# A change to a kernel

A Trainium2 kernel in raw Bass. Each change is traced through the code before it is run; then its result is given, and at the end why.

## The inputs

The reference program's inputs, by name, type and shape:

~~~text
x: float32 [8, 112, 256]
ctx_1024: float32 [8, 375, 256]
g_xattn: float32 [2]
g_ffn: float32 [2]
L0_xattn_Wq: float32 [256, 256]
L0_xattn_Wkv: float32 [256, 512]
L0_xattn_Wp: float32 [256, 256]
L0_xattn_bp: float32 [256]
L0_xattn_ln_g: float32 [16]
L0_xattn_ln_b: float32 [16]
L0_ffn_weight: float32 [256, 256]
L0_ffn_aux_weight1: float32 [256, 256]
L0_ffn_aux_weight2: float32 [256, 256]
L0_ffn_bias: float32 [256]
L1_xattn_Wq1: float32 [256, 512]
L1_xattn_Wk1: float32 [256, 512]
L1_xattn_Wv1: float32 [256, 512]
L1_xattn_Wk2: float32 [256, 512]
L1_xattn_Wv2: float32 [256, 512]
L1_xattn_Wo: float32 [512, 256]
L1_xattn_bo: float32 [256]
L1_ffn_gate_w: float32 [8, 256]
L1_ffn_gate_up_proj: float32 [8, 2048, 256]
L1_ffn_down_proj: float32 [8, 256, 1024]
~~~

## The kernel

This version passes the check below. Parts that the changes do not touch are left out, as marked.

~~~python
import itertools
import numpy as np
import concourse.bass as bass
from concourse import mybir
from contextlib import ExitStack
F = mybir.dt.float32
FR = mybir.dt.float32r
I32 = mybir.dt.int32
U32 = mybir.dt.uint32
ALU = mybir.AluOpType
ACT = mybir.ActivationFunctionType
AX = mybir.AxisListType
NB, NQ, NC, D = 8, 112, 375, 256
# ... lines 14 to 22 left out
        self.entries, self.ordinal, self.total = [], {}, {}
    def put(self, stage, *i):
        self.total[stage] = self.total.get(stage, 0) + 1
# ... lines 26 to 32 left out
    def wait_ge(self, sem, value):
        if self.met[-1].get(sem.name, 0) < value:
            self.eng.wait_ge(sem, value)
            self.met[-1][sem.name] = value
def matmul3(e, out, a, b, start, stop):
    (ah, al), (bh, bl) = a, b
    e.matmul(out, ah, bh, start=start, stop=False)
    e.matmul(out, ah, bl, start=False, stop=False)
    return e.matmul(out, al, bh, start=False, stop=stop)
def f_(ap):
    return ap.bitcast(F)
NPAIR = NB * H1 // 2
LAST_A = 2 * NB - 1
SPLIT_FROM = 2
PAIRED = [(n, f) for n in range(NB, 2 * NB) for f in range(H1 // 2)]
NQUAD = NB * H0 // 4
# ... lines 49 to 52 left out
    if stage in ("wo", "f2"):
        return "res", i[0] % NB, 2 if stage == "f2" else 1 if i[0] < NB else 3
    if stage in ("kp", "v"):
# ... lines 56 to 58 left out
FIRST = ((-30, "stats0", 0), (-29.76, "rs0", 0), (-29, "wq"), (-24.69, "norm", 0, 0), (-25, "gain"),
# ... lines 60 to 64 left out
         (-1.2, "spq", 0), (-0.8, "spqc", 0), (-3.88, "rs0", 1), (-8, "kp", 1, 1, 0), (-7.0, "kp", 1, 1, 1),
         (-6.2, "kq", 1, 1), (-2.2, "kss", 1, 1), (-0.5, "norm", 1, 0), (1.36, "xt", 1, 0), (1.3, "xtc", 1, 0),
         (1.2, "kp", 1, 0, 0), (3.8, "kp", 1, 0, 1), (4.9, "kq", 1, 0), (6.4, "kss", 1, 0), (4.4, "ksc", 1, 1),
         (6.5, "spk", 1, 0), (6.86, "spkc", 1, 0), (9.2, "spk", 1, 1), (9.8, "spkc", 1, 1), (12.2, "ksc", 1, 0),
         (13, "qaff", 1), (14.6, "spk", 1, 2), (15.2, "spkc", 1, 2), (17.5, "spq", 1), (18.1, "spqc", 1))
PREP = ((-36, "cs"), (-32.63, "norm", 0), (-32.44, "kp", 1, 0), (-32.74, "xt", 0), (-30.56, "xtc", 0), (-29.47, "kp", 1, 1),
        (-28.27, "kq", 1), (-26.72, "kss", 1), (-26.6, "kp", 0, 0), (-23.9, "kp", 0, 1), (-22.7, "kq", 0),
        (-21.2, "kss", 0), (-21.16, "ksc", 1), (-18.4, "spk", 0), (-17.8, "spkc", 0), (-15.6, "spk", 1),
        (-15.1, "spkc", 1), (-14.9, "ksc", 0), (-13.74, "qaff"), (-9.86, "spq"), (-7.99, "spqc"), (-7.96, "spk", 2),
        (-6.44, "spkc", 2))
VALUES = ((-14.52, "v", 1, 0), (-13.63, "vc", 1), (-0.32, "v", 0, 0), (2.34, "v", 0, 1), (4.55, "vc", 0))
TAIL0 = ((28.92, "ob"), (31.1, "obT"), (30.86, "aw"), (33.11, "awT"), (33.66, "aT"), (42.94, "wo"),
         (44.11, "res", 1), (47.8, "stats", 1), (52.03, "norm", 1), (72.8, "xt", 1), (72.61, "xtc", 1), (75.4, "f2"),
         (77.43, "res", 2), (78.72, "rtanh"), (79, "radd"), (79.6, "stats", 2), (82.32, "norm", 2), (84.25, "xt", 2),
# ... lines 79 to 88 stand in the diff
         (23.31, "xtc", 3), (24.34, "rt0"), (23.91, "rt1"), (26.62, "rt2"), (28.05, "rt3"), (32.49, "rt4"),
         (33.31, "rt5"))
TAIL_LAST = ((1.58, "rv"), (4.84, "rb"), (6.92, "rbc"), (8.1, "aT"), (9.72, "wo"), (10.67, "res", 3),
# ... lines 92 to 97 stand in the diff
    TQ, TP, TL = 5.5, 6.4, 4.4
    T1 = TQ * NQUAD + 4
    def at(time, *entry):
        timed.append((time, len(timed), entry))
    for d, stage, *i in FIRST:
        at(d, stage, *i)
    for b in range(1, NB):
        at(-11 + 0.3 * b, "stats0", b)
    for b in range(NB):
        t = 4 * TQ * b
        for d, stage, *i in (PREP if b >= 2 else ()) + (VALUES if b >= 1 else ()) + TAIL0:
            at(t + d, stage, b, *i)
    for k, stage in enumerate(("ff0", "ff0c", "ff1", "ff1c", "ff2", "ff2c")):
        at((9.5, 11.7, 16.5, 19.7, 21.5, 24.7)[k], stage)
    for q in range(NQUAD):
        for d, stage in QUAD:
            at(TQ * q + d, stage, q)
# ... lines 115 to 121 stand in the diff
            at(pair_at[p] + d, stage, n, f)
        if f == H1 // 2 - 1:
# ... lines 124 to 133 stand in the diff
        order.put(*entry)
    return order
def expert_order():
    order = Order()
    put = order.put
# ... lines 139 to 182 left out
def build(nc, A, out):
    ctx = ExitStack()
    with ctx:
# ... lines 186 to 188 left out
        def s(name):
            if name not in sems:
                sems[name] = ctx.enter_context(nc.semaphore("s_" + name))
            return sems[name]
# ... lines 193 to 200 left out
        ps = ctx.enter_context(nc.psum_tensor("ps", [128, 8, 512], F))
# ... lines 202 to 211 left out
        w1n = ("Wq1", "Wk1", "Wv1", "Wk2", "Wv2")
        B = overlay(30720,
                    [("CT", 6000, F)] + [(n, 1024, F) for n in w1n] +
# ... lines 215 to 223 stand in the diff
        def tile(name, *shape):
            a = B[name][0:shape[0], :]
# ... lines 226 to 239 left out
        W1 = {n: tile(n, 128, 2, 512) for n in w1n}
        WO = tile("WO", 128, 4, 256)
        WR, WL = [B[f"WR{i}"] for i in range(3)], [B[f"WL{i}"] for i in range(3)]
        WH = [B[f"WH{i}"] for i in range(2)]
        WS, XGf = overlay(3584, [("WS", 3584, F)], [("XGf", 3584, FR)]).values()
        XTf, XTo = overlay(1792, [("XT", 1792, F)], [("XTo", 1536, FR)]).values()
        XT = XTf[:, :].rearrange("p (a b) -> p a b", a=2)
        def cols(o, a, b):
            return WS[:, o:o + a * b].rearrange("p (a b) -> p a b", a=a)
        Wq0, Wkv, Wp = cols(0, 2, 256), cols(512, 2, 512), cols(1536, 2, 256)
# ... lines 250 to 261 left out
        sq = sb("sq", [125, 2, 512])
# ... lines 263 to 266 left out
        rT, ob, aw, aT = S2[:, 512:960], S2[:, 512:960], S2[0:NQ, 1024:1536], S2[:, 1536:1984]
        FT, FC = (S2[:, o:o + 512].rearrange("p (a b) -> p a b", a=2) for o in (2048, 2560))
        tt = sb("tt", [NQ, 2, D])
        G, Bt = (S2[0:NQ, i * 256:(i + 1) * 256] for i in range(2))
        CS = [tile(f"CS{i}", 128, 2, 2, 376) for i in range(2)]
# ... lines 272 to 277 stand in the diff
        cnt = sb("cnt", [NQ, NE + 1], I32)
        dec = sb("dec", [NQ, NE])
        ebase = sb("ebase", [NQ, NE])
        base_ = sb("base", [NQ, 2, NE])
# ... lines 282 to 288 stand in the diff
                                              ("own", "rows_e", "rows_f", "rows_g", "own_i", "rows_i"))
        choice_i = sb("choice_i", [NQ, 2, NB], I32)
        own_far, token = sb("own_far", [128, NE]), sb("token", [128, 2, 3])
        Y2 = B["WR2"][0:NQ, 0:NB * 512].rearrange("p (c b d) -> p c b d", b=NB, c=2)
        Y7 = B["WR2"][0:NQ, NB * 512:NB * 768].rearrange("p (b d) -> p b d", b=NB)
        Y2f = B["WR1"][0:NQ, 0:NB * 512].rearrange("p (c b d) -> p c b d", b=NB, c=2)
        xs = nc.dram_tensor("xs", [NE * NT, ROW], F).ap()
        ys = nc.dram_tensor("ys", [ZERO_ROWS + NE * 3 * 128, D], F).ap()
# ... lines 297 to 312 left out
        order, moe = attention_order(), expert_order()
        o_ = order.n
# ... lines 315 to 326 left out
        def emptied(*entries):
            values = {}
            for entry in entries:
                k, n = bank_use[entry]
                values[k] = max(values.get(k, 0), n)
            return [(s(f"bank{k}"), v) for k, v in values.items()]
# ... lines 333 to 342 left out
        def scores_of(n):
            return pair(n, H1 // 2)
# ... lines 345 to 367 left out
        def tensor_attention(e, w):
# ... lines 369 to 373 left out
            for stage, *i in order.entries:
                keep_warm(e, w, stage, *i)
                if stage == "xt":
# ... lines 377 to 379 left out
                    w.wait_ge(s("norm"), o_("norm", b, r))
# ... lines 381 to 383 left out
                    t.then_inc(s("xt"), 1)
                elif stage == "kp":
                    b, p, z = i
                    bk = bank(stage, b, p, 0) if z else take(stage, b, p, 0)
                    if b < SPLIT_FROM:
# ... lines 389 to 395 stand in the diff
                        for sem_, v in emptied(("xt", b, 0)):
                            w.wait_ge(sem_, v)
                        for k in range(2):
                            t = e.matmul(ps[0:NQ, bk, 256:512], XT[:, k, b * NQ:(b + 1) * NQ], Wq0[:, k, :],
                                         start=(k == 0), stop=(k == 1))
                    else:
                        t = context0(e, ps[0:125, bk, z * 256:(z + 1) * 256], b, 2 if p == 0 else z, slice(0, 256))
                    if z:
                        t.then_inc(s("kp"), 1)
                elif stage == "v":
# ... lines 406 to 412 stand in the diff
                        t.then_inc(s("v"), 1)
                elif stage == "spk":
                    b, j = i
                    bk = take(stage, b, j)
                    w.wait_ge(s("ksc"), o_("ksc", b, 0 if j == 2 else 1))
# ... lines 418 to 423 left out
                elif stage == "spq":
                    b, = i
                    bk = take(stage, b)
                    w.wait_ge(s("qaff"), 3 * (b + 1))
# ... lines 428 to 498 left out
                elif stage == "ff2":
                    bk = take(stage)
                    w.wait_ge(s("in_FW"), 48)
                    for sem_, v in emptied(("ff1",)):
# ... lines 503 to 507 left out
                    t.then_inc(s(stage), 1)
# ... lines 509 to 550 stand in the diff
                    t.then_inc(s("v1"), 1)
                elif stage == "S":
# ... lines 553 to 560 left out
                    for sem_, v in emptied(("k1", b, f), ("q1", b)):
# ... lines 562 to 594 left out
                        for sem_, v in emptied(*(("v1", b, j) for j in range(4))):
# ... lines 596 to 620 left out
                elif stage == "awT":
                    n, = i
                    bk = take(stage, n)
                    for sem_, v in emptied(("obT", n)):
# ... lines 625 to 627 left out
                                        ident[0:NQ, 0:NQ])
                    t.then_inc(s("awT"), 1)
# ... lines 630 to 645 stand in the diff
                    bk = take(stage, b)
                    for sem_, v in emptied(("ff2",), ("xt", b, 1)):
                        w.wait_ge(sem_, v)
                    for k in range(2):
                        t = e.matmul(ps[0:NQ, bk, 0:256], XT[:, k, b * NQ:(b + 1) * NQ], FW[0][:, k, :],
                                     start=(k == 0), stop=(k == 1))
                    t.then_inc(s("f2"), 1)
                elif stage == "rt0":
# ... lines 654 to 656 left out
                    for sem_, v in emptied(("xt", b, 3)):
# ... lines 658 to 670 left out
        def tensor_experts(e, w):
# ... lines 672 to 678 left out
            for stage, *i in moe.entries:
# ... lines 680 to 709 left out
                elif stage == "down":
# ... lines 711 to 714 left out
                    for t_ in range(2):
                        if dc == 0 and x > 0:
                            w.wait_ge(s(f"yc{t_}"), x)
                        for c2 in range(2):
                            o, wo = c2 * 256 + t_ * 128, 4096 + (2 * dc + c2) * 256
# ... lines 720 to 816 left out
        def vector_attention(e, w):
            for stage, *i in order.entries:
# ... lines 819 to 826 left out
                elif stage == "gain":
                    w.wait_ge(s("in_g"), 16)
                    w.wait_ge(s("in_bt"), 16)
                    e.scalar_tensor_tensor(Bt, G, 4.0, Bt, ALU.mult, ALU.mult).then_inc(s("dve0"), 1)
                    w.wait_ge(s("dve0"), Q_SET + 1)
                    e.scalar_tensor_tensor(G, G, 4.0, G, ALU.mult, ALU.mult).then_inc(s("dve0"), 1)
                elif stage in ("cs", "cs1"):
                    n = context_split(stage, *i)
                    buf = CS[i[0] % 2]
# ... lines 836 to 844 stand in the diff
                    k = 2 * o_("stats", b, r)
                    w.wait_ge(s("radd"), radd_value(b, r))
                    e.bn_stats(st[:, b, :], X[:, b, :]).then_inc(s("stats"), 1)
                    w.wait_ge(s("stats"), k - 1)
                    e.bn_aggr(mv[:, b, :], st[:, b, :]).then_inc(s("stats"), 1)
                elif stage == "norm":
# ... lines 851 to 853 left out
                    else:
                        w.wait_ge(s("rstd"), 2 * o_("stats", b, r))
                    e.tensor_scalar(XN[:, b, 0:D], X[:, b, :], mv[:, b, 0:1], rstd[:, b:b + 1], ALU.subtract,
                                    ALU.mult).then_inc(s("norm"), 1)
                elif stage == "kss":
                    b, p = i
                    for sem_, v in emptied(("kp", b, p, 0)):
# ... lines 861 to 893 left out
                                    ALU.subtract).then_inc(bank_sem("k1", b, f), 1)
# ... lines 895 to 900 left out
                                           ALU.subtract).then_inc(bank_sem("q1", b), 1)
# ... lines 902 to 923 left out
                elif stage == "aT" and i[0] == LAST_A:
                    n, = i
                    w.wait_ge(s("wo"), n)
# ... lines 927 to 933 stand in the diff
                    b, = i
                    w.wait_ge(s("av0"), 4 * (b + 1))
# ... lines 936 to 938 left out
                elif stage == "aw":
                    b, = i
                    if b >= 1:
                        w.wait_ge(s("awT"), b)
# ... lines 943 to 946 left out
                    e.tensor_tensor(aw[:, 0:256].rearrange("p (h d) -> p h d", d=16), pv[:, :, 0:16],
                                    rd[:, :].unsqueeze(2).to_broadcast([NQ, 16, 16]),
                                    ALU.mult).then_inc(bank_sem("obT", b), 1)
                elif stage == "res":
# ... lines 951 to 957 left out
                    if r != 2:
                        w.wait_ge(s("act0"), 1)
                        for sem_, v in emptied(src):
                            w.wait_ge(sem_, v)
                        e.scalar_tensor_tensor(X[:, b, :], tt[:, b % 2, :], tg[0:NQ, gi:gi + 1], X[:, b, :],
                                               ALU.mult, ALU.add).then_inc(s("radd"), 1)
                elif stage == "radd":
                    b, = i
                    w.wait_ge(s("rtanh"), b + 1)
                    e.scalar_tensor_tensor(X[:, b, :], tt[:, b % 2, :], tg[0:NQ, 2:3], X[:, b, :],
                                           ALU.mult, ALU.add).then_inc(s("radd"), 1)
                elif stage == "split":
                    split_low(e, w, *i)
                elif stage in ("rt1", "rt2", "rt3", "rt4", "rt5"):
# ... lines 972 to 982 stand in the diff
            return radd_order.index((b, r)) + 1
        def keys_copy(e, w, b, j):
            w.wait_ge(s("spk"), o_("spk", b, j))
# ... lines 986 to 1008 left out
        def vector_route(e, w, stage, b):
# ... lines 1010 to 1041 left out
            else:
# ... lines 1043 to 1052 left out
                at = c + 18
# ... lines 1054 to 1070 left out
        def vector_experts(e, w):
# ... lines 1072 to 1081 left out
            for stage, *i in moe.entries:
# ... lines 1083 to 1122 left out
                elif stage == "far":
                    with e.If(count[NE] > 384):
                        w.met.append(dict(w.met[-1]))
                        for x in range(NE):
                            with e.If(count[x] > 384):
                                w.met.append(dict(w.met[-1]))
                                for c in range(6):
                                    cs = slice(c * 1024, (c + 1) * 1024)
# ... lines 1131 to 1157 left out
        def split_low(e, w, x, c):
            cs = slice(c * 1024, (c + 1) * 1024)
# ... lines 1160 to 1185 left out
        def scalar_attention(e, w):
            for stage, *i in order.entries:
                if stage == "xtc":
                    b, r = i
                    w.wait_ge(s("xt"), o_("xt", b, r))
                    e.activation(XT[:, :, b * NQ:(b + 1) * NQ],
# ... lines 1192 to 1198 stand in the diff
                    buf = CS[b % 2]
                    w.wait_ge(s("in_ct2"), 16)
                    w.wait_ge(s("pool0"), PAD_SET)
                    if stage == "cs" and b >= SPLIT_FROM + 2 or stage == "cs1" and b < 2:
                        last = b - 2 if stage == "cs" else NB - 2 + b
                        for p in range(2):
                            w.wait_ge(s("kp"), o_("kq", last, p))
                            w.wait_ge(s("v"), o_("vc", last, p))
                    elif stage == "cs1":
                        for f in range(4):
# ... lines 1209 to 1224 stand in the diff
                    w.wait_ge(s("kp"), o_("kq", b, p))
                    w.wait_ge(s("dve0"), PS_SET)
                    if b:
                        w.wait_ge(s("kss"), o_("kss", b - 1, p))
                        w.wait_ge(s("ksc"), o_("ksc", b - 1, p))
                    e.activation(sq[:, p, :], ps[0:125, bank("kp", b, p, 0), :], ACT.Square)
                    e.activation(kraw[:, p, :], ps[0:125, bank("kp", b, p, 0), :], ACT.Copy).then_inc(bank_sem("kp", b, p, 0), 1)
                elif stage == "vc":
                    b, p = i
                    w.wait_ge(s("v"), o_("vc", b, p))
# ... lines 1235 to 1300 left out
                                 ACT.Copy).then_inc(bank_sem("v1", b, j), 1)
                elif stage == "S":
# ... lines 1303 to 1307 left out
                    for z in range(2):
# ... lines 1309 to 1311 left out
                        e.activation(P[:, k, 0:487], ps[0:NQ, z, 0:487], ACT.Exp, bias=nm[:, k:k + 1],
                                     accum_out=rsum[:, k:k + 1] if i[0] < LAST_A else rsum_last[:, h:h + 1]).then_inc(
                                         s("prob"), 1)
                elif stage == "T":
                    pt_copy(e, w, *i, 0)
                elif stage == "rbc":
# ... lines 1318 to 1324 stand in the diff
                    if n < NB:
# ... lines 1326 to 1334 stand in the diff
                        w.wait_ge(sem_, v)
                    e.activation(tt[:, b % 2, :], tt[:, b % 2, :], ACT.Tanh).then_inc(s("rtanh"), 1)
                elif stage == "split":
                    if i[1] == 0:
                        w.wait_ge(s("v1"), order.total["v1"])
                    if i[1] >= 4:
                        w.wait_ge(s("scores"), scores_of(2 * NB - 2))
                    split_high(e, w, *i)
                elif stage == "rt1":
                    b, = i
# ... lines 1345 to 1350 stand in the diff
            e.activation(ve[:, 0:1], mhalf[0:NQ, 0:1], ACT.Silu)
            w.wait_ge(s("rt4"), NB)
            count = counts(e, w)
            for stage, *i in moe.entries:
                if stage == "split":
                    if i == [1, 0]:
                        w.wait_ge(s("scores"), scores_of(2 * NB - 1))
                        w.wait_ge(s("av"), scores_of(2 * NB - 1))
                    split_high(e, w, *i)
                elif stage == "xin":
                    x, = i
                    w.wait_ge(s("xin"), x + 1)
                    e.activation(XGT[:, x % 2, 0, :], ps[:, PAIRS[pair_use[(stage, x)] % 3][0], :],
                                 ACT.Copy).then_inc(s("xina"), 1)
# ... lines 1365 to 1394 left out
                elif stage == "far":
                    with e.If(count[NE] > 384):
                        w.met.append(dict(w.met[-1]))
                        for x in range(NE):
                            with e.If(count[x] > 384):
# ... lines 1400 to 1402 left out
                                for c in range(6):
                                    cs = slice(c * 1024, (c + 1) * 1024)
# ... lines 1405 to 1428 left out
        def split_high(e, w, x, c):
            cs = slice(c * 1024, (c + 1) * 1024)
# ... lines 1431 to 1451 left out
        def pool_attention(e, w):
            for stage, *i in order.entries:
# ... lines 1454 to 1477 left out
                elif stage == "qaff":
# ... lines 1479 to 1483 left out
                    e.memset(qn[:, :, 16:17], 0.0).then_inc(s("qaff"), 1)
                    e.tensor_tensor(qn[:, :, 0:16], qn[:, :, 0:16], g, ALU.mult).then_inc(s("qaff"), 1)
                    w.wait_ge(s("qaff"), 3 * b + 2)
                    e.tensor_tensor(qn[:, :, 0:16], qn[:, :, 0:16], be, ALU.add).then_inc(s("qaff"), 1)
                elif stage == "rconst":
                    e.iota(ebi[:, 0, :], pattern=[[NT, NE]], base=0, channel_multiplier=0).then_inc(s("rconst"), 1)
                    e.iota(ebi[:, 1, :], pattern=[[-1, NE]], base=NE, channel_multiplier=0).then_inc(s("rconst"), 1)
                    w.wait_ge(s("rconst"), 1)
                    e.tensor_copy(ebase[:, :], ebi[:, 0, :]).then_inc(s("rconst"), 1)
                    w.wait_ge(s("rconst"), 2)
                    e.tensor_copy(dec[:, :], ebi[:, 1, :]).then_inc(s("rconst"), 1)
                    w.wait_ge(s("rconst"), 3)
                    e.tensor_copy(base_[:, 0, :], ebase[:, :]).then_inc(s("rconst"), 1)
                    w.wait_ge(s("ksc"), order.total["ksc"])
                    e.memset(ones[:, :], 1.0).then_inc(s("rconst"), 1)
                    w.wait_ge(s("rconst"), 6)
# ... lines 1500 to 1507 stand in the diff
                    e.tensor_copy(XN[:, :, D + 1:ROW], choice_i[:, 0, :]).then_inc(s("rconst"), 1)
                    b = 0
                    for to, n in XN2s:
                        e.tensor_copy(to[:, :, D + 1:ROW], choice_i[:, 1, b:b + n]).then_inc(s("rconst"), 1)
                        b += n
                    e.iota(own_i[:, 0:NE - 1, :], pattern=[[384, NE - 1], [128, 3]], base=ZERO_ROWS,
# ... lines 1514 to 1522 stand in the diff
                    w.wait_ge(s("rinv"), p + 1)
                    for z in range(2):
                        k = 2 * (p % 2) + z
                        e.tensor_scalar(P[:, k, 0:487], P[:, k, 0:487], rinv[:, k:k + 1], None,
                                        ALU.mult).then_inc(s("psc"), 1)
                elif stage == "rt5":
                    b, = i
                    w.wait_ge(s("norm"), o_("norm", b, 3))
# ... lines 1531 to 1536 left out
        def rows_of(e, w, x):
            given, n = EX[:, x, :, 1], 4 * x
# ... lines 1539 to 1545 stand in the diff
                e.tensor_tensor(token[:, 1, :], token[:, 0, :], given, ALU.add).then_inc(s("rows"), 1)
                w.wait_ge(s("rows"), n + 2)
# ... lines 1548 to 1550 left out
            e.tensor_tensor(rows_f[:, x, :], rows_e[:, x, :], own[:, x, :], ALU.mult).then_inc(s("rows"), 1)
# ... lines 1552 to 1605 left out
        def sync_start(e, w):
            def pk(name):
                return A[name].rearrange("(k p) n -> p k n", p=128)
            e.dma_start(Wkv[:, :, :], pk("L0_xattn_Wkv")).then_inc(s("in_Wkv"), 16)
# ... lines 1610 to 1612 left out
            e.dma_start(CT[:, :, 375:750], pk("ctxT")[:, :, 375:750]).then_inc(s("in_ct1"), 16)
            e.dma_start(X[:, 2:NB, :], A["x"][2:NB].rearrange("b p d -> p b d")).then_inc(s("in_x"), 16)
            e.dma_start(CT[:, :, 750:3000], pk("ctxT")[:, :, 750:3000]).then_inc(s("in_ct2"), 16)
            e.dma_start(Wp[:, :, :], pk("L0_xattn_Wp")).then_inc(s("in_Wp"), 16)
            for k, n in enumerate(("L0_xattn_bp", "L0_ffn_bias", "L1_xattn_bo")):
                e.dma_start(bias[:, k, :], A[n].partition_broadcast(NQ)).then_inc(s("in_b"), 16)
# ... lines 1619 to 1626 stand in the diff
            w.wait_ge(s("sc0"), 8)
            dz = xs.rearrange("(p r) d -> p (r d)", p=128)
# ... lines 1629 to 1633 left out
        def sync_experts(e, w):
            for stage, *i in moe.entries:
                if stage == "load":
                    x, c = i
                    w.wait_ge(s("v1"), order.total["v1"])
                    if x == 1:
                        w.wait_ge(s("scores"), scores_of(2 * NB - 2))
                        w.wait_ge(s("av"), scores_of(2 * NB - 2))
                    if x == 2:
                        w.wait_ge(s("scores"), scores_of(2 * NB - 1))
                        w.wait_ge(s("wo"), order.total["wo"])
# ... lines 1645 to 1722 left out
        def _(e):
# ... lines 1724 to 1729 left out
        def _(e):
# ... lines 1731 to 1735 left out
        def _(e):
# ... lines 1737 to 1741 left out
        def _(e):
# ... lines 1743 to 1748 left out
        def _(e):
# ... lines 1750 to 1774 left out
~~~

## The check

Each version is built for the chip and then run in the instruction-level simulator with its race detector on. The run must end, and the outputs must be finite and agree with the reference within bounds. A version can fail by a data race, a semaphore race, a deadlock, NaN or inf, wrong values, a read of memory that it has not written, or a refusal by the build. The simulator fills memory that was never written with NaN and refuses most reads of bytes that still belong to an earlier tile.

## Change 1, to the kernel above

~~~diff
--- before.py
+++ after.py
@@ -79,10 +79,10 @@
          (84.68, "xtc", 2))
 PAIR = ((0.31, "S"), (3.2, "sc"), (9.1, "T"), (12.1, "V"))
 PAIR_LAST = ((-0.91, "S"), (4.41, "T"), (9.69, "V"))
-FIRST1 = ((-18, "cs1"), (-13.5, "k1", 0), (-11.6, "k1c", 0), (-11.5, "k1", 1), (-9.6, "k1c", 1), (-9.5, "k1", 2), (-7.6, "k1c", 2),
+FIRST1 = ((-13.6, "xs1"), (-18, "cs1"), (-13.5, "k1", 0), (-11.6, "k1c", 0), (-11.5, "k1", 1), (-9.6, "k1c", 1), (-9.5, "k1", 2), (-7.6, "k1c", 2),
           (-7.5, "k1", 3), (-5.31, "k1c", 3), (-5.1, "q1"), (-3.6, "q1c"), (-3.5, "v1", 0), (-1.6, "v1c", 0),
           (-1.5, "v1", 1), (-0.77, "v1c", 1), (-0.67, "v1", 2), (1.23, "v1c", 2), (7.6, "v1", 3), (10.67, "v1c", 3))
-PREP1 = ((-3, "cs1"), (0.8, "k1", 0), (3.12, "k1c", 0), (4.2, "k1", 1), (6.1, "k1c", 1), (6.96, "k1", 2), (8.25, "k1c", 2),
+PREP1 = ((0.5, "xs1"), (-3, "cs1"), (0.8, "k1", 0), (3.12, "k1c", 0), (4.2, "k1", 1), (6.1, "k1c", 1), (6.96, "k1", 2), (8.25, "k1c", 2),
          (10.6, "k1", 3), (12.5, "k1c", 3), (13.6, "q1"), (15.5, "q1c"), (16.2, "v1", 0), (18.1, "v1c", 0),
          (20, "v1", 1), (21.9, "v1c", 1), (21.85, "v1", 2), (23.25, "v1", 3), (23.75, "v1c", 2), (25.15, "v1c", 3))
 TAIL1 = ((12.96, "aT"), (14.41, "wo"), (16.12, "res", 3), (18.96, "stats", 3), (20.63, "norm", 3), (22.55, "xt", 3),
@@ -92,6 +92,9 @@
              (12.58, "stats", 3), (13.49, "norm", 3), (14.22, "xt", 3), (14.48, "xtc", 3), (15.77, "rt0"),
              (18.07, "rt1"), (19.41, "rt2"), (19.96, "rt3"), (22.21, "rt4"), (24.61, "rt5"))
 SPLIT = ((4.0, 0), (4.74, 1), (6.9, 2), (15.65, 3), (15.74, 4), (22.13, 5))
+WEIGHTS0 = ((6, "wkv", 0), (27, "wkv", 1), (140, "w2", 0), (150, "w2", 1))
+WEIGHTS1 = ((-17.5, "cs1", 1), (-16.5, "w1", 0, 0), (-16, "w1", 0, 1), (-15, "w1", 1, 0), (-14.5, "w1", 1, 1),
+            (-10, "w1", 2, 0), (-9, "w1", 2, 1), (27, "w1", 3, 0), (28, "w1", 3, 1))
 WARM = {("kp", 0, 1, 0): 36, ("spk", 0, 0): 26, ("spk", 0, 2): 24, ("xt", NB - 1, 3): 18, ("rt4", NB - 1): 26, ("xin", 0): 56}
 def attention_order():
     order, timed = Order(), []
@@ -115,7 +118,8 @@
     pair_at = [T1 + TP * p if p < NPAIR - 4 else T1 + TP * (NPAIR - 4) + TL * (p - NPAIR + 4) for p in range(NPAIR)]
     for b in range(NB):
         for d, stage, *i in PREP1 if b else FIRST1:
-            at(pair_at[4 * max(b - 1, 0)] + d, stage, b, *i)
+            if (stage, b) != ("cs1", 1):
+                at(pair_at[4 * max(b - 1, 0)] + d, stage, b, *i)
     for p, (n, f) in enumerate(PAIRED):
         last = n == 2 * NB - 1
         for d, stage in PAIR_LAST if last else PAIR:
@@ -124,10 +128,10 @@
             for d, stage, *i in TAIL_LAST if last else TAIL1:
                 at(pair_at[p] + d, stage, n if stage in ("rv", "rb", "rbc", "aT", "wo") else n - NB, *i)
     at(T1 + 5, "rconst")
-    at(6, "wkv", 0)
-    at(27, "wkv", 1)
-    at(140, "w2", 0)
-    at(150, "w2", 1)
+    for d, stage, *i in WEIGHTS0:
+        at(d, stage, *i)
+    for d, stage, *i in WEIGHTS1:
+        at(T1 + d, stage, *i)
     for d, c in SPLIT:
         at(pair_at[NPAIR - 4] + d, "split", 0, c)
     for _, _, entry in sorted(timed):
@@ -215,9 +219,11 @@
                     [("KT0", 1504, F), ("QA0", 448, F), ("QB0", 448, F), ("V00", 1536, F), ("ZT", 1032, F),
                      ("CS0", 1504, FR), ("_0", 1272, F), ("KN0", 2048, F), ("KN1", 2048, F), ("kraw", 1024, F), ("KT1", 1504, F),
                      ("QA1", 448, F), ("QB1", 448, F), ("V01", 1536, F), ("CS1", 1504, FR), ("_5", 272, F), ("WO", 1024, F)],
-                    [("_1", 9072, F), ("Wk2l", 1024, FR), ("Wv2l", 1024, FR), ("KK0", 3904, FR), ("QL0", 896, FR),
+                    [("Wq1a", 512, FR), ("Woa", 512, FR), ("_1", 1976, F), ("Wq1b", 512, FR), ("Wob", 512, FR),
+                     ("_2", 1976, F)] + [(n + "l", 1024, FR) for n in w1n] + [ ("KK0", 3904, FR), ("QL0", 896, FR),
                      ("_6", 1672, F), ("VV0", 2048, F), ("KK1", 3904, FR), ("QL1", 896, FR), ("VV1", 2048, F),
-                     ("XN2a", 1432, F), ("_7", 1504, F), ("XN2b", 272, F)],
+                     ("XN2a", 1432, F), ("_7", 1504, F), ("XN2b", 272, F),
+                     ("WOl", 1024, FR)],
                     [("WR0", 6144, F), ("_3", 6144, F), ("WR1", 6144, F), ("_4", 6144, F), ("WR2", 6144, F)],
                     [("WL0", 6144, FR), ("WH0", 6144, FR), ("WL1", 6144, FR), ("WH1", 6144, FR), ("WL2", 6144, FR)])
         S2, HTf = overlay(4096, [("S2", 4096, F)], [("HTf", 4096, FR)]).values()
@@ -272,6 +278,13 @@
         Wkvs = [t.rearrange("p (a b) -> p a b", a=2) for t in (HTf[:, 3072:4096], XGf[:, 512:1536])]
         W2s = [[t.rearrange("p (a b) -> p a b", a=2) for t in hl] for hl in
                ((XGf[:, 2560:3584], B["Wk2l"][:, :]), (HTf[:, 2048:3072], B["Wv2l"][:, :]))]
+        W1s = [[(W.rearrange("p a b -> p (a b)")[:, 512 * k:512 * k + 512], high[k], low[:, 512 * k:512 * k + 512])
+                for k in range(2)] for W, high, low in
+               ((W1["Wk1"], (XGf[:, 1024:1536], HTf[:, 0:512]), B["Wk1l"]),
+                (W1["Wv1"], (XGf[:, 0:512], XGf[:, 512:1024]), B["Wv1l"]),
+                (W1["Wq1"], (B["Wq1a"][:, :], B["Wq1b"][:, :]), B["Wq1l"]), (WO, (B["Woa"][:, :], B["Wob"][:, :]), B["WOl"]))]
+        XS = [HTf[:, 3072 + 448 * k:3520 + 448 * k].rearrange("p (v k n) -> p v k n", v=2, k=2) for k in range(2)]
+        aTs = HTf[:, 1536:1984], HTf[:, 992:1440]
         R = {n: sb("r_" + n, [NQ, NB, NE]) for n in ("p", "e1", "o1", "e2", "o2", "p2", "m", "t", "u")}
         r1 = {n: sb("q_" + n, [NQ, NB]) for n in ("mx", "z", "v1", "v2", "a", "b", "s1", "s2", "d")}
         i1, i2 = sb("i1", [NQ, NB], U32), sb("i2", [NQ, NB], U32)
@@ -282,7 +295,7 @@
         ebi = sb("ebi", [NQ, 2, NE], I32)
         tri, ones = sq[0:NQ, 0, 0:NQ], sq[0:NQ, 1, 0:NQ]
         XN2s = [(t[0:NQ, 0:k * ROW].rearrange("p (a b) -> p a b", a=k), k) for t, k in
-                ((B["XN2a"], 5), (B["XN2b"], 1), (S2[:, 3072:4096], 2))]
+                ((B["XN2a"], 5), (B["XN2b"], 1), (sq[:, 0, 112:512], 1), (sq[:, 1, 112:512], 1))]
         XN2 = [t[:, i, :] for t, k in XN2s for i in range(k)]
         EX = sb("EX", [128, NE, 3, 2])
         own, rows_e, rows_f, rows_g, own_i, rows_i = (sb(n, [128, NE, 3], I32 if n[-1] == "i" else F) for n in
@@ -389,7 +402,7 @@
                         w.wait_ge(s("in_ct0" if b < 1 else "in_ct1"), 16)
                         w.wait_ge(s("dve0"), KV_SET)
                     else:
-                        w.wait_ge(s("ws"), 1)
+                        w.wait_ge(s("ws"), split_of("wkv", 0))
                         w.wait_ge(s("cs"), context_split("cs", b))
                     if (p, z) == (0, 1):
                         w.wait_ge(s("dve0"), Q_SET)
@@ -406,7 +419,7 @@
                     b, p, z = i
                     bk = bank(stage, b, p, 0) if z else take(stage, b, p, 0)
                     if b >= SPLIT_FROM:
-                        w.wait_ge(s("ws"), 2)
+                        w.wait_ge(s("ws"), split_of("wkv", 1))
                         w.wait_ge(s("cs"), context_split("cs", b))
                     t = context0(e, ps[0:125, bk, z * 256:(z + 1) * 256], b, 2 if p else z, slice(256, 512))
                     if z or p:
@@ -509,42 +522,42 @@
                 elif stage == "k1":
                     b, f = i
                     bk = take(stage, b, f)
-                    xb = XT[:, :, b * NQ:(b + 1) * NQ]
-                    w.wait_ge(s("ws"), 4)
+                    w.wait_ge(s("ws"), split_of("w2", 1))
                     w.wait_ge(s("cs"), context_split("cs1", b))
                     for k in range(2):
                         matmul3(e, ps[:, bk, NQ:488], [W_[:, k, f * 128:(f + 1) * 128] for W_ in W2s[0]],
                                 [CS[b % 2][:, v, k, :] for v in range(2)], k == 0, k == 1)
-                    w.wait_ge(s("in_Wk1"), 16)
-                    for sem_, v in emptied(("xt", b, 2)):
-                        w.wait_ge(sem_, v)
+                    w.wait_ge(s("ws"), split_of("w1", 0, 1))
+                    w.wait_ge(s("xs1"), b + 1)
                     for k in range(2):
-                        t = e.matmul(ps[:, bk, 0:NQ], W1["Wk1"][:, k, f * 128:(f + 1) * 128], xb[:, k, :],
-                                     start=(k == 0), stop=(k == 1))
+                        t = matmul3(e, ps[:, bk, 0:NQ], [W_[:, f * 128:(f + 1) * 128] for W_ in W1s[0][k][1:]],
+                                    [XS[b % 2][:, v, k, :] for v in range(2)], k == 0, k == 1)
                     t.then_inc(s("k1"), 1)
                 elif stage == "q1":
                     b, = i
                     bk = take(stage, b)
-                    xb = XT[:, :, b * NQ:(b + 1) * NQ]
-                    w.wait_ge(s("in_Wq1"), 16)
+                    w.wait_ge(s("ws"), split_of("w1", 2, 1))
+                    w.wait_ge(s("xs1"), b + 1)
                     for f in range(4):
                         for k in range(2):
-                            t = e.matmul(ps[:, bk, f * NQ:(f + 1) * NQ], W1["Wq1"][:, k, f * 128:(f + 1) * 128],
-                                         xb[:, k, :], start=(k == 0), stop=(k == 1))
+                            t = matmul3(e, ps[:, bk, f * NQ:(f + 1) * NQ],
+                                        [W_[:, f * 128:(f + 1) * 128] for W_ in W1s[2][k][1:]],
+                                        [XS[b % 2][:, v, k, :] for v in range(2)], k == 0, k == 1)
                     t.then_inc(s("q1"), 1)
                 elif stage == "v1":
                     b, j = i
                     bk = take(stage, b, j)
                     if j == 0:
-                        w.wait_ge(s("in_Wv1"), 16)
+                        w.wait_ge(s("ws"), split_of("w1", 1, 1))
+                        w.wait_ge(s("xs1"), b + 1)
                     else:
-                        w.wait_ge(s("ws"), 4)
+                        w.wait_ge(s("ws"), split_of("w2", 1))
                         w.wait_ge(s("cs"), context_split("cs1", b))
                     off = (j - 1) * 125
                     for k in range(2):
                         if j == 0:
-                            t = e.matmul(ps[0:NQ, bk, :], XT[:, k, b * NQ:(b + 1) * NQ], W1["Wv1"][:, k, :],
-                                         start=(k == 0), stop=(k == 1))
+                            t = matmul3(e, ps[0:NQ, bk, :], [XS[b % 2][:, v, k, :] for v in range(2)],
+                                        W1s[1][k][1:], k == 0, k == 1)
                         else:
                             t = matmul3(e, ps[0:125, bk, :], [CS[b % 2][:, v, k, off:off + 125] for v in range(2)],
                                         [W_[:, k, :] for W_ in W2s[1]], k == 0, k == 1)
@@ -630,16 +643,20 @@
                 elif stage == "wo":
                     n, = i
                     bk = take(stage, n)
-                    nt, W = (2, Wp) if n < NB else (4, WO)
-                    w.wait_ge(s("in_Wp" if n < NB else "in_WO"), 16)
                     if n < NB:
+                        w.wait_ge(s("in_Wp"), 16)
                         for sem_, v in emptied(("awT", n)):
                             w.wait_ge(sem_, v)
+                        for g in range(2):
+                            t = e.matmul(ps[0:NQ, bk, 0:256], aT[:, g * NQ:(g + 1) * NQ], Wp[:, g, :],
+                                         start=(g == 0), stop=(g == 1))
                     else:
+                        w.wait_ge(s("ws"), split_of("w1", 3, 1))
                         w.wait_ge(s("aT1"), n - NB + 1)
-                    for g in range(nt):
-                        t = e.matmul(ps[0:NQ, bk, 0:256], aT[:, g * NQ:(g + 1) * NQ], W[:, g, :],
-                                     start=(g == 0), stop=(g == nt - 1))
+                        for g in range(4):
+                            cs = slice(256 * (g % 2), 256 * (g % 2) + 256)
+                            t = matmul3(e, ps[0:NQ, bk, 0:256], [a[:, g * NQ:(g + 1) * NQ] for a in aTs],
+                                        [W_[:, cs] for W_ in W1s[3][g // 2][1:]], g == 0, g == 3)
                     t.then_inc(s("wo"), 1)
                 elif stage == "f2":
                     b, = i
@@ -836,9 +853,14 @@
                     w.wait_ge(s("csa"), n)
                     e.tensor_tensor(buf[:, 1, :, 0:NC], CT[:, :, i[0] * NC:(i[0] + 1) * NC], f_(buf[:, 0, :, 0:NC]),
                                     ALU.subtract).then_inc(s("cs"), 1)
-                elif stage in ("wkv", "w2"):
-                    W, high, low, n = weights_split(stage, *i)
-                    w.wait_ge(s("wsa"), n)
+                elif stage == "xs1":
+                    b, = i
+                    w.wait_ge(s("xsa"), b + 1)
+                    e.tensor_tensor(XS[b % 2][:, 1, :, :], XT[:, :, b * NQ:(b + 1) * NQ], f_(XS[b % 2][:, 0, :, :]),
+                                    ALU.subtract).then_inc(s("xs1"), 1)
+                elif stage in ("wkv", "w2", "w1"):
+                    W, high, low = weights_split(stage, *i)
+                    w.wait_ge(s("wsa"), split_of(stage, *i))
                     e.tensor_tensor(low, W, f_(high), ALU.subtract).then_inc(s("ws"), 1)
                 elif stage == "stats":
                     b, r = i
@@ -927,7 +949,17 @@
                     w.wait_ge(s("av"), scores_of(n))
                     for sem_, v in emptied(("rb", n)):
                         w.wait_ge(sem_, v)
-                    e.tensor_tensor(aT[:, :], ps[:, 4, 0:4 * NQ], rT, ALU.mult).then_inc(s("aT1"), 1)
+                    e.tensor_tensor(rT, ps[:, 4, 0:4 * NQ], rT, ALU.mult).then_inc(s("aT_last"), 1)
+                    w.wait_ge(s("aT1a"), NB)
+                    e.tensor_tensor(aTs[1], rT, f_(aTs[0]), ALU.subtract).then_inc(s("aT1"), 1)
+                elif stage == "aT" and i[0] >= NB:
+                    n, = i
+                    if n == NB:
+                        w.wait_ge(s("awT"), NB)
+                    else:
+                        w.wait_ge(s("wo"), n)
+                    w.wait_ge(s("aT1a"), n - NB + 1)
+                    e.tensor_tensor(aTs[1], ps[:, 4, 0:4 * NQ], f_(aTs[0]), ALU.subtract).then_inc(s("aT1"), 1)
                 elif stage == "T":
                     pt_copy(e, w, *i, 1)
                 elif stage == "ob":
@@ -972,11 +1004,15 @@
                     vector_route(e, w, stage, *i)
         def context_split(stage, b):
             return b - SPLIT_FROM + 1 if stage == "cs" else NB - SPLIT_FROM + b + 1
-        def weights_split(stage, k):
+        def split_of(stage, *i):
+            return [x for x in order.entries if x[0] in ("wkv", "w2", "w1")].index((stage, *i)) + 1
+        def weights_split(stage, *i):
             if stage == "wkv":
-                cs = slice(256 * k, 256 * k + 256)
-                return Wkv[:, :, cs], Wkvs[0][:, :, cs], Wkvs[1][:, :, cs], k + 1
-            return W1["Wv2" if k else "Wk2"], *W2s[k], k + 3
+                cs = slice(256 * i[0], 256 * i[0] + 256)
+                return Wkv[:, :, cs], Wkvs[0][:, :, cs], Wkvs[1][:, :, cs]
+            if stage == "w2":
+                return W1["Wv2" if i[0] else "Wk2"], *W2s[i[0]]
+            return W1s[i[0]][i[1]]
         radd_order = [(x[1], x[2] if x[0] == "res" else 2) for x in order.entries
                       if x[0] == "radd" or x[0] == "res" and x[2] != 2]
         def radd_value(b, r):
@@ -1192,7 +1228,7 @@
                                  ps[:, bank("xt", b, r), 0:2 * NQ].rearrange("p (k n) -> p k n", k=2),
                                  ACT.Copy).then_inc(bank_sem("xt", b, r), 1)
                     if r == 3:
-                        w.wait_ge(s("rconst"), 12)
+                        w.wait_ge(s("rconst"), 13)
                         e.activation(XN2[b][:, 0:D], XN[:, b, 0:D], ACT.Copy).then_inc(s("xn2"), 1)
                 elif stage in ("cs", "cs1"):
                     b, = i
@@ -1209,16 +1245,34 @@
                             w.wait_ge(s("k1"), o_("k1", b - 2, f))
                             w.wait_ge(s("v1"), o_("v1", b - 2, f))
                     e.activation(buf[:, 0, :, 0:NC], CT[:, :, b * NC:(b + 1) * NC], ACT.Copy).then_inc(s("csa"), 1)
-                elif stage in ("wkv", "w2"):
-                    k, = i
-                    W, high, _, _ = weights_split(stage, k)
+                elif stage == "xs1":
+                    b, = i
+                    for sem_, v in emptied(("xt", b, 2)):
+                        w.wait_ge(sem_, v)
+                    if b < 2:
+                        context_weights_left(w)
+                    else:
+                        w.wait_ge(s("q1"), b - 1)
+                        for f in range(4):
+                            w.wait_ge(s("k1"), o_("k1", b - 2, f))
+                        w.wait_ge(s("v1"), o_("v1", b - 2, 0))
+                    e.activation(XS[b % 2][:, 0, :, :], XT[:, :, b * NQ:(b + 1) * NQ], ACT.Copy).then_inc(s("xsa"), 1)
+                elif stage in ("wkv", "w2", "w1"):
+                    W, high, _ = weights_split(stage, *i)
                     if stage == "wkv":
                         w.wait_ge(s("dve0"), KV_SET)
                         for b, p in itertools.product(range(SPLIT_FROM), range(2)):
-                            w.wait_ge(s("v" if k else "kp"), o_("vc" if k else "kq", b, p))
+                            w.wait_ge(s("v" if i[0] else "kp"), o_("vc" if i[0] else "kq", b, p))
+                    elif stage == "w2":
+                        w.wait_ge(s("in_W1"), 96)
+                        w.wait_ge(s("ff2"), 1)
                     else:
-                        w.wait_ge(s("in_Wv2" if k else "in_Wk2"), 16)
-                        w.wait_ge(s("ff2"), 1)
+                        w.wait_ge(s("in_W1"), 96)
+                        if i[0] < 2:
+                            context_weights_left(w)
+                            w.wait_ge(s("qaff"), 3 * NB)
+                        else:
+                            w.wait_ge(s("cs"), context_split("cs1", 1 if i[0] == 2 else 2))
                     e.activation(high, W, ACT.Copy).then_inc(s("wsa"), 1)
                 elif stage == "kq":
                     b, p = i
@@ -1318,7 +1372,7 @@
                     n, = i
                     w.wait_ge(s("rb"), 1)
                     e.activation(rT, ps[:, bank("rb", n), 0:4 * NQ], ACT.Copy).then_inc(bank_sem("rb", n), 1)
-                elif stage == "aT" and i[0] < LAST_A:
+                elif stage == "aT":
                     n, = i
                     if n >= 1:
                         w.wait_ge(s("wo"), n)
@@ -1326,9 +1380,12 @@
                         w.wait_ge(s("awT"), n + 1)
                         e.activation(aT[:, 0:2 * NQ], ps[:, bank("awT", n), 0:2 * NQ], ACT.Copy).then_inc(
                             bank_sem("awT", n), 1)
+                    elif n < LAST_A:
+                        w.wait_ge(s("av"), scores_of(n))
+                        e.activation(aTs[0], ps[:, 4, 0:4 * NQ], ACT.Copy).then_inc(s("aT1a"), 1)
                     else:
-                        w.wait_ge(s("av"), scores_of(n))
-                        e.activation(aT[:, :], ps[:, 4, 0:4 * NQ], ACT.Copy).then_inc(s("aT1"), 1)
+                        w.wait_ge(s("aT_last"), 1)
+                        e.activation(aTs[0], rT, ACT.Copy).then_inc(s("aT1a"), 1)
                 elif stage == "rtanh":
                     b, = i
                     for sem_, v in emptied(("f2", b)):
@@ -1345,6 +1402,9 @@
                     for sem_, v in emptied(("rt0", b)):
                         w.wait_ge(sem_, v)
                     e.activation(R["u"][:, b, :], R["t"][:, b, :], ACT.Exp).then_inc(s("rexp"), 1)
+        def context_weights_left(w):
+            w.wait_ge(s("kp"), order.total["kq"])
+            w.wait_ge(s("v"), order.total["vc"])
         def scalar_experts(e, w):
             w.wait_ge(s("rstd"), 2 * order.total["stats"])
             w.wait_ge(s("norm"), order.total["norm"])
@@ -1500,8 +1560,6 @@
                     e.affine_select(out=tri[:, :], in_=ones[:, :], compare_op=ALU.is_ge, fill=0.0, base=-1,
                                     pattern=[[1, NQ]], channel_multiplier=-1).then_inc(s("rconst"), 1)
                     w.wait_ge(s("av0"), NQUAD)
-                    w.wait_ge(s("kp"), order.total["kq"])
-                    w.wait_ge(s("v"), order.total["vc"])
                     e.iota(choice_i[:, :, :], pattern=[[NT, 2], [1, NB]], base=1,
                            channel_multiplier=NB).then_inc(s("rconst"), 1)
                     w.wait_ge(s("rconst"), 8)
@@ -1514,9 +1572,9 @@
                            channel_multiplier=1).then_inc(s("rconst"), 1)
                     e.iota(own_i[:, NE - 1, :], pattern=[[128, 3]], base=ZERO_ROWS + 384 * (NE - 1) - LAST,
                            channel_multiplier=1).then_inc(s("rconst"), 1)
-                    w.wait_ge(s("rconst"), 14)
+                    w.wait_ge(s("rconst"), 15)
                     e.tensor_copy(own[:, :, :], own_i[:, :, :]).then_inc(s("rconst"), 1)
-                    w.wait_ge(s("rconst"), 15)
+                    w.wait_ge(s("rconst"), 16)
                     e.tensor_scalar(own_far[:, :], own[:, :, 2], -float(FAR), None, ALU.add).then_inc(s("rconst"), 1)
                 elif stage == "sc":
                     p = pair(*i)
@@ -1539,7 +1597,7 @@
             for k in (2 * (x % 2), 2 * (x % 2) + 1):
                 w.wait_ge(s(f"xg{k}"), 32 * (x // 2 + 1))
             w.wait_ge(s("xg4"), 32 * (x + 1))
-            w.wait_ge(s("rconst"), 16)
+            w.wait_ge(s("rconst"), 17)
             if x == NE - 1:
                 e.tensor_scalar(token[:, 0, :], given, float(NT), -float(NT), ALU.is_gt, ALU.mult).then_inc(s("rows"), 1)
                 w.wait_ge(s("rows"), n + 1)
@@ -1619,8 +1677,8 @@
             for k, n in enumerate(("L0_ffn_weight", "L0_ffn_aux_weight1", "L0_ffn_aux_weight2")):
                 e.dma_start(FW[k][:, :, :], pk(n)).then_inc(s("in_FW"), 16)
             for n in w1n:
-                e.dma_start(W1[n], pk("L1_xattn_" + n)).then_inc(s("in_" + n), 16)
-            e.dma_start(WO, pk("L1_xattn_Wo")).then_inc(s("in_WO"), 16)
+                e.dma_start(W1[n], pk("L1_xattn_" + n)).then_inc(s("in_W1"), 16)
+            e.dma_start(WO, pk("L1_xattn_Wo")).then_inc(s("in_W1"), 16)
             e.dma_start(GW[:, :, :], pk("gate_wT")).then_inc(s("in_GW"), 16)
         def sync_attention(e, w):
             w.wait_ge(s("dve0"), ZT_SET)
~~~

### Trace

1. Inventory, in diff order.
 - Order tables: `xs1` is added, `cs1` 1 moves to T1-17.5, and WEIGHTS1 adds eight `w1` entries.
 - Overlay B: Wq1a/b, Woa/b, five `...l` tiles and WOl.
 - W1s is defined over XGf/HTf and `B` tiles, XS and aTs over HTf; the last two tiles of XN2s move from S2 to `sq`.
 - Tensor: kp, v, k1, q1, v1 and wo use `split_of` values, and L1 matmuls become `matmul3`.
 - Vector: xs1, w1 and aT. Scalar: xs1, w1, aT and `context_weights_left`.
 - Pool: two waits dropped, rconst counts moved by one. Sync: six loads share `in_W1`.

2. Overlay sums, in 4-byte words.
 - List one: CT 0-6000, Wq1 6000, Wk1 7024, Wv1 8048, Wk2 9072, Wv2 10096, KT0 11120, ..., V01 26384-27920, CS1 27920-29424, WO 29696-30720.
 - List two: Wq1a 0-512, Woa 512-1024, pad to 3000, Wq1b 3000-3512, Wob 3512-4024, pad to 6000. Wq1l is at 6000, Wk1l at 7024, and so on to 11120. KK0 is at 11120, XN2b ends at 29696, and WOl is 29696-30720.
 - The total is exactly 30720, so the build has room. Each low tile lies on its own fp32 source, as Wk2l did.

3. Weight counts. Order is wkv0 (6), wkv1 (27), w2 (140, 150), w1 (163.5, 164, 165, 165.5, 170, 171, 207, 208) with T1 = 5.5*32+4 = 180. `split_of` gives 1 to 12; scalar raises `wsa` and vector raises `ws` in that order. `in_W1` reaches 6*16 = 96 and is only waited at 96, so no partial sum can satisfy it.

4. Is CT finished when Wq1a/Wq1b are written? They cover columns 0-512 of both halves, batches 0 and 1. `context_split("cs1", 1)` = 8, after both readers of batch 1. The direct tensor reads of batches 0 and 1 precede the kp/v counts that cs1 waits on. Woa/Wob cover columns 512-1024, batches 1 and 2, and wait for value 9. cs1 2 is at T1+22.6 and w1 3 at T1+27. The write side is ordered.

5. Other high halves. XGf[0:1536] held Wq0 and the Wkv low part; `context_weights_left` waits for all kp and v. HTf[0:512] held G and Bt; `w.wait_ge(s("qaff"), 3 * NB)` covers the printed readers. XS, 3072-3968, held the Wkv high part, covered for b<2 by the same helper. For b=2, q1>=1, all k1 of 0 and v1(0,0) free XS[0]; b=7 waits on batch 5 the same way. Vector follows `xsa`, and tensor follows `xs1`.

6. cs1 1 at 162.5: CS[1] last served b=7, whose values matmuls are at 156.34, earlier in the order. Its wait can be met, so no cycle appears.

7. aT for n=8: scalar writes aTs[0] after wo>=8, raises aT1a to 1; vector waits awT>=8 before covering part of `aw`, then raises aT1 to 1. For n=15, vector forms rT and raises aT_last, scalar copies and raises aT1a to 8, vector subtracts and raises aT1 to 8. The handshake alternates correctly. Bank 4 is read first by scalar, then by vector, for n=8 to 14, so the two reads do not collide.

8. rconst: four XN2 copies make counts 10 to 13, the two iotas 14 and 15, own 16, own_far 17. The printed waits 13, 15, 16 and 17 agree. The `sq` columns 112:512 are written after the ksc total, and tri/ones stay in columns 0:112. Dropping the kp/v waits fits leaving S2[3072:4096].

9. Who next writes Woa and Wob after they are filled? The third list is `[("WR0", 6144, F), ("_3", 6144, F), ("WR1", 6144, F), ...`, so WR0 is words 0-6144 and contains 512-1024 and 3512-4024. WL0 in the fourth list is the same range. The loads in `sync_experts` wait `w.wait_ge(s("v1"), order.total["v1"])` for every x; only x == 2 adds `w.wait_ge(s("wo"), order.total["wo"])`. That wait matched the old reader, since WO at 29696 lies in WR2.

10. Is x = 0 really WR0? The scalar split of expert 0 waits for v1 at chunk 0 and for scores of n=14 from chunk 4. WH0 chunk 4 is 6144+4096 = 10240 to 11264, and crosses KK0 at 11120, the even-n buffer. So expert 0 uses WR0/WH0. The DMA line itself is left out.

11. When does it land? v1(7,3) is at pair_at[24]+23.25, before pair_at[28]. `split 0 0` is at pair_at[28]+4.0 in the attention order, so chunk 0 must be loaded by then for the split to have data. The n=15 aT and wo come later: wo(15) needs aT1 = 8, which needs scalar's last aT, behind split entries 0 to 4 in scalar's queue. Tensor then reads `W1s[3][g // 2][1:]`, whose high half for g=0,1 is Woa and for g=2,3 is Wob.

12. Does anything printed order the load after wo? The v1 total says nothing about wo: wo of n=14 and 15 follow the last v1. The old wo read WO in WR2 and was safe from expert 0. The new wait in w1 3 orders only the write of Woa/Wob, never their last read. Sync's DMA into words 512-1024 and tensor's matmul3 reads are therefore unordered. The load of words 2048-4096 does the same to Wob. The low-part split by vector into WL0 lands there too.

13. Weighing: placement, counts and handshakes hold. The fault is the lifetime of Woa/Wob, now inside the expert 0 load area and guarded by the v1 total alone. The data would also be wrong for wo(15), but the unordered DMA write against matmul reads is met first with the detector on. The forecast is a data race on B words 512-1024.

Verdict before the run: it fails with a data race (chance of passing: 5 in 100).

### Result

The version read memory that it had not written, or went out of bounds.

~~~text
RuntimeError: Attempt to read data for sbuf tensor Woa (id: 40) accessed memory that's potentially conflicting with
  - WL0 (line 202, 
~~~

## Trying a fix

Steps 9 to 12 name it: the refused read is of Woa (id 40), and the cut message names WL0 (line 202), which shares its bytes. Expert 0 needs the wo total before loading, with its splits placed where that wait can be met.

~~~diff
--- before.py
+++ after.py
@@ -92,5 +92,5 @@
              (12.58, "stats", 3), (13.49, "norm", 3), (14.22, "xt", 3), (14.48, "xtc", 3), (15.77, "rt0"),
              (18.07, "rt1"), (19.41, "rt2"), (19.96, "rt3"), (22.21, "rt4"), (24.61, "rt5"))
-SPLIT = ((4.0, 0), (4.74, 1), (6.9, 2), (15.65, 3), (15.74, 4), (22.13, 5))
+SPLIT = ((38.5, 0), (38.6, 1), (38.7, 2), (38.8, 3), (38.9, 4), (39.0, 5))
 WEIGHTS0 = ((6, "wkv", 0), (27, "wkv", 1), (140, "w2", 0), (150, "w2", 1))
 WEIGHTS1 = ((-17.5, "cs1", 1), (-16.5, "w1", 0, 0), (-16, "w1", 0, 1), (-15, "w1", 1, 0), (-14.5, "w1", 1, 1),
@@ -1695,4 +1695,5 @@
                     x, c = i
                     w.wait_ge(s("v1"), order.total["v1"])
+                    w.wait_ge(s("wo"), order.total["wo"])
                     if x == 1:
                         w.wait_ge(s("scores"), scores_of(2 * NB - 2))
~~~

Every load now follows the last read of Woa and Wob, and the splits follow their loads. The last attention entry, rt5, is at 13.2 + 24.61 = 37.81 on SPLIT's clock, so splits from 38.5 block nothing that wo needs. Space and split counts stay. The left-out load and split waits could hide a dependency, and another reused tile may still fail, but the ordering looks sound. Chance of passing: 80 in 100.

The patched version passed the check.

The run confirms that Woa and Wob can stay in `B` once expert 0 follows the last `wo`; it was not run on a chip. The patch cures the fault but orders more than needed: of expert 0's three loads only those of words 0-2048 and 2048-4096 overlap these tiles, yet all three wait. Expert 0's splits now follow every attention entry, and its loads follow the last `wo`. No run tested the wait or the moved splits alone, and the forecast named the left-out load and split waits as a risk.

## Why change 1 failed

Step 12 and the first sentence of the try name the shared bytes; the order of events decides the verdict. `SPLIT` put `split 0 0` at pair_at[28]+4.0. `aT` 14 falls at pair_at[27]+12.96 = pair_at[28]+6.56, and `wo` 14 at +8.01. Vector therefore issues `split_low` for words 0 to 1024 before the `aT` 14 subtraction, and `wo` 14 waits for that through `aT1`. The lines in which `split_low` writes are left out; that they write `WL0` is inferred from its place as the low part, and the message names `WL0`. The rule is the simulator's: most reads of bytes now owned by another tensor are refused, and this one was. That the refused read is `wo` 14 is likely, since the message names tensors and no stage.

Before the change `wo` read `WO` at word 29696, inside `WR2`, whose load waits for `order.total["wo"]`. By the code's order a chip would multiply by expert weights too (not run).

The trace in hindsight. Steps 9 and 10 found the right bytes. Step 12 went wrong: "Sync's DMA into words 512-1024 and tensor's matmul3 reads are therefore unordered." It tested only whether the load waits for `wo`, never the other direction. `aT` 14 follows `split 0 0` on both scalar and vector. If the split waits for its loaded chunk, as its use of the data requires, the chain is load, split, `aT`, `wo`: ordered, with the wrong owner at the end. Step 11 had half of this, for `wo` 15 only, and missed that `wo` 14 is already late.

Step 13 then ranked a race first and called wrong data secondary. `Wob`, words 3512 to 4024, lies in chunk 3, whose load may still have been unordered with `wo` 14; no run shows it. The patched version keeps both overlaps and puts each load after the last `wo`.

To carry over. When a new tile shares an overlay with a later owner, compare its last read with the owner's first write in both directions through the queues and semaphores. If the write is forced to come first and the reader's engine has waited for its completion, directly or through other engines, expect the ownership check, which refuses most such reads, and not a race. If neither is forced to come first, the two race.
